# A change to a kernel

A Trainium2 kernel in raw Bass. Each change is traced through the code before it is run; then its result is given, and at the end why.

## The inputs

The reference program's inputs, by name, type and shape:

~~~text
x: float32 [8, 256, 256]
ctx_2048: float32 [8, 64, 256]
mask_Bx1xSxS2_ff0: float32 [8, 1, 256, 64]
mask_BxS2_ik0: int32 [8, 64]
L0_xattn_Wq: float32 [256, 256]
L0_xattn_bq: float32 [256]
L0_xattn_Wk: float32 [256, 64]
L0_xattn_bk: float32 [64]
L0_xattn_Wv: float32 [256, 64]
L0_xattn_bv: float32 [64]
L0_xattn_Wo: float32 [256, 256]
L0_xattn_bo: float32 [256]
L0_xattn_gamma: float32 [256]
L0_xattn_beta: float32 [256]
L1_xattn_q_w: float32 [256, 256]
L1_xattn_q_b: float32 [256]
L1_xattn_kv_w: float32 [256, 512]
L1_xattn_kv_b: float32 [512]
L1_xattn_out_w: float32 [256, 256]
L1_xattn_out_b: float32 [256]
L1_xattn_postnorm_w: float32 [256]
L1_xattn_mlp_w1: float32 [256, 1024]
L1_xattn_mlp_b1: float32 [1024]
L1_xattn_mlp_w2: float32 [1024, 256]
L1_xattn_mlp_b2: float32 [256]
L2_xattn_w_q: float32 [256, 256]
L2_xattn_w_k: float32 [256, 256]
L2_xattn_w_v: float32 [256, 256]
L2_xattn_w_o: float32 [256, 256]
L2_xattn_alpha: float32 []
L3_xattn_ln1_scale: float32 [256]
L3_xattn_ln1_offset: float32 [256]
L3_xattn_wq1: float32 [256, 2048]
L3_xattn_bq1: float32 [2048]
L3_xattn_wk1: float32 [256, 2048]
L3_xattn_bk1: float32 [2048]
L3_xattn_wv1: float32 [256, 2048]
L3_xattn_bv1: float32 [2048]
L3_xattn_wo1: float32 [2048, 256]
L3_xattn_bo1: float32 [256]
L3_xattn_bias_k1: float32 [1, 1, 16, 128]
L3_xattn_bias_v1: float32 [1, 1, 16, 128]
L3_xattn_ln2_scale: float32 [256]
L3_xattn_ln2_offset: float32 [256]
L3_xattn_wq2: float32 [256, 2048]
L3_xattn_bq2: float32 [2048]
L3_xattn_wk2: float32 [256, 2048]
L3_xattn_bk2: float32 [2048]
L3_xattn_wv2: float32 [256, 2048]
L3_xattn_bv2: float32 [2048]
L3_xattn_wo2: float32 [2048, 256]
L3_xattn_bo2: float32 [256]
L3_xattn_bias_k2: float32 [1, 1, 16, 128]
L3_xattn_bias_v2: float32 [1, 1, 16, 128]
L3_xattn_ln_mlp_scale: float32 [256]
L3_xattn_ln_mlp_offset: float32 [256]
L3_xattn_w_fc1: float32 [256, 1024]
L3_xattn_b_fc1: float32 [1024]
L3_xattn_w_fc2: float32 [1024, 256]
L3_xattn_b_fc2: float32 [256]
~~~

## The kernel

This version passes the check below. Parts that the changes do not touch are left out, as marked.

~~~python
from contextlib import ExitStack
import numpy as np
import concourse.bass as bass
from concourse import mybir
F32 = mybir.dt.float32
I32 = mybir.dt.int32
F32R = mybir.dt.float32r
BF16 = mybir.dt.bfloat16
ALU = mybir.AluOpType
ACT = mybir.ActivationFunctionType
X = mybir.AxisListType.X
PARTS = ((0, 0), (0, 1), (1, 0))
# ... lines 13 to 18 left out
P = 128
D = 256
KT = D // P
B = 8
# ... lines 23 to 32 left out
H1, D1 = 16, 16
QUADS, PIECES, UNITS = H1 // 4, 5, 2 * H1
# ... lines 35 to 38 left out
F = 1024
FT = F // P
CH = 512
# ... lines 42 to 64 left out
class Steps:
    def __init__(self, sem, name, steps):
        self.sem, self.steps, self.per, self.k = sem(name), list(steps), len(steps), 0
        assert len(set(self.steps)) == self.per, name
    def now(self, i, step):
        return (i + 1) * self.per + (self.steps.index(step) + 1)
    def prev(self, i, step):
        return i * self.per + (self.steps.index(step) + 1)
    def end(self, iterations):
        return (iterations + 1) * self.per
    def did(self, step):
        assert self.steps[self.k % self.per] == step, (step, self.steps[self.k % self.per])
        self.k += 1
        return 1
class Tally:
    def __init__(self, sem, name, per, owned):
        self.sem, self.per, self.seed = sem(name), per, per + 1
# ... lines 82 to 88 left out
        self.sem, self.per, self.seed = earlier.sem, per, earlier.end(iterations)
# ... lines 90 to 94 left out
def build(nc, io, out):
    ctx = ExitStack()
    with ctx:
# ... lines 98 to 101 left out
        ps = ctx.enter_context(nc.psum_tensor("ps", [P, 8, 512], F32))
# ... lines 103 to 109 left out
        def const(name, k=0):
            return cst[:, CONST[name][0] + k:CONST[name][0] + k + 1]
# ... lines 112 to 130 left out
        vc1 = sb("vc1", [P, B, H1, D1 + 1], where=attn01)
# ... lines 132 to 138 left out
        ones = sb("ones", [P, P], where=l0)
# ... lines 140 to 184 left out
        def mlp_tiles(m, raw_a, raw_b, where):
            part = lambda name, shape: [sb(f"{name}{m}_{c}", shape, F32R, where=where) for c in ("high", "low")]
            if m == 3:
                wa, h_high = part("wa", [P, KT, F]), sb("hid3_high", [P, FT, CH], F32R, where=where)
                wb, h_low = sb("wb3", [P, FT, 2, D], F32R, where=where), sb("hid3_low", [P, FT, CH], F32R, where=where)
                return dict(raw_a=raw_a, raw_b=raw_b, wa=wa, wb=wb, h=[h_high, h_low],
                            hf=[sb(f"hidf3_{t}", [P, CH], where=where) for t in range(2)],
# ... lines 192 to 197 left out
        m1 = mlp_tiles(1, xT[:, 0, :].rearrange("p (k f) -> p k f", k=KT), xT[:, 1, :].rearrange("p (f d) -> p f d", f=FT), mlp1)
# ... lines 199 to 242 left out
        m3 = mlp_tiles(3, bun_m3[:, 0:KT * F].rearrange("p (k f) -> p k f", k=KT),
                       bun_m3[:, KT * F:].rearrange("p (f d) -> p f d", f=FT), fin)
# ... lines 245 to 247 left out
        mvm = [sb(f"mvm{t}", [P, 4], where=fin) for t in range(QC)]
        fin.close()
        dma_x, dma_xT0, dma_xT, dma_c, dma_rowv, dma_w0, dma_w1, dma_w2, dma_m, dma_mi, dma_k, dma_m1, dma_m3 = [
# ... lines 251 to 258 stand in the diff
            return {k: Tally(sem, f"{stage}_{k}", n, owned) for k, n in per.items()}
        def counting_on(stage, **names):
            return {k: LaterTally(stage[name], B, 1) for k, name in names.items()}
        own_pe, own_act, own_dve, own_pool = [], [], [], []
        E0 = tallies("l0_pe", own_pe, q=1, scores=4, turned_a=4, turned_b=4, values=4, heads=4, heads_turned=2, projected=2, normed_turned=2)
        A0 = tallies("l0_act", own_act, q_high=1, heads_out=4, weights=4, high=4, heads_turned=2, normed_turned=2, normalised=2)
        D0t = tallies("l0_dve", own_dve, q_low=1, masked=4, maxima=4, inverse=2, heads=2, sums=2, stats=2,
                      mean=2, eps=2, normed=2)
        G0s = tallies("l0_pool", own_pool, k_high=1, k_low=1, shifted=4, root=2, scaled=2, rows=2, bias=2)
        E1 = tallies("l1_pe", own_pe, k_ctx=1, q=1, k=1, v=1, scores=UNITS, max_turned=1, pieces=QUADS * PIECES, heads=QUADS,
                     heads_back=2, heads_turned=1, projected=1, normed_turned=1)
        A1 = tallies("l1_act", own_act, q=1, k=1, q_high=1, k_high=1, v=1, max_high=1, weights=QUADS * PIECES, heads=QUADS,
                     heads_turned=1, normed_turned=1, k_ctx=1, k_ctx_high=1)
        D1t = tallies("l1_dve", own_dve, maxima=UNITS, max_low=1, inverse=2, heads=2, sums=1, squares=2,
                      mean=1, normed=1)
        G1 = tallies("l1_pool", own_pool, k_ctx_rest=1, k_ctx_mid=1, k_ctx_low=1, rows=2, values_zero=2, values_ones=2, q_rest=1, k_rest=1, q_mid=1, k_mid=1, q_low=1, k_low=1, values=1,
# ... lines 275 to 278 left out
        dma_max = sem("loaded_maxima")
        def mlp_counts(earlier, iterations, **names):
            return {k: LaterTally(earlier[name], 1 if name.startswith("k_ctx") else iterations, per)
# ... lines 282 to 290 stand in the diff
                          (DM, dict(h_low=FT, wa_low=4, wb_high=4, x_high=1, stats=QC, mean=QC, eps=QC, normed=QC, first=QC, rows=QC)),
                          (GM, dict(x_low=1, wb_low=4, root=QC, xb=QC))):
            turns = lambda k: 1 if k in ("wa_high", "wa_low", "wb_high", "wb_low") else NCH
            of.append({k: LaterTally(of[0][k], turns(k) if k not in ("turned", "xc", "stats", "mean", "eps", "normed", "root") else 0, per)
                       for k, per in steps.items()})
        AM[1]["wb_high"] = Tally(sem, "mlp3_act_wb_high", 4, own_act)
        GM[1]["wa_low"] = Tally(sem, "mlp3_pool_wa_low", 4, own_pool)
        E2 = mlp_counts(E1, B, keys=("q", 1), keys_q=("k", 1), values=("v", 1), values_out=("max_turned", 2), turned=("pieces", 1),
                        scores=("heads_turned", 1), weights_turned=("projected", 1), out=("normed_turned", 1))
        A2 = mlp_counts(A1, B, keys=("q", 1), keys_q=("k", 1), values=("k_high", 1), values_out=("v", 2), turned=("max_high", 1),
                        weights=("normed_turned", 1), weights_turned=("k_ctx_high", 1))
        D2 = mlp_counts(G1, B, maxima=("q_rest", 1), shift=("k_rest", 1), sum=("q_mid", 1), inverse=("k_mid", 1), rows=("mask", 1))
        EH = counting_on(E0, keys="q", values="scores", scores="turned_a", out="heads", rest="projected")
        DH = counting_on(D0t, out="q_low", offset="masked", centred="normed", small="maxima", bias_sum="eps", differences="mean",
                         ctx_low="stats", scaled="sums")
        DH.update(tallies("heads_dve", own_dve, keys=1, values=1))
# ... lines 307 to 311 left out
        E3 = tallies("attn_pe", own_pe, normed=2, scores=2, turned_a=2, turned_b=2, out=2)
        D3t = tallies("attn_dve", own_dve, stats=2, mean=2, eps=2, normed=2, max=2, floor=2, shifted=2, sum=2, inverse=2, rows=2)
        A3 = tallies("attn_act", own_act, normed=2, weights=2, copied_a=2, copied_b=2)
        G3 = tallies("attn_pool", own_pool, root=2, bias=2, weights=2)
# ... lines 316 to 384 left out
        def _(sp):
            sp.dma_start(cT[:, :, :], io["ctxT"]).then_inc(dma_c, 16)
            sp.dma_start(w0[:, :], io["w0"]).then_inc(dma_w0, 16)
            sp.dma_start(cst[:, :], io["const"]).then_inc(dma_k, 16)
# ... lines 389 to 398 left out
            def wait(t, i, k=0):
                sp.wait_ge(t.sem, t.at(i, k))
                settle(sp)
            def rows1(tiles):
                for t in tiles:
                    sp.dma_start(qs1[t][MASK_ROW:MASK_ROW + 1, :, :], oz1[0:H1, 0:S]).then_inc(dma_stack[t], 16)
                    sp.dma_start(ks1[t][MASK_ROW:MASK_ROW + 1, :, 0:S], oz1[2 * H1:3 * H1, 0:S]).then_inc(dma_stack[t], 16)
                    sp.dma_start(ks1[t][MAX_ROW:MAX_ROW + 2, :, :], oz1[0:2 * H1, :]).then_inc(dma_stack[t], 16)
# ... lines 407 to 417 left out
            def load1(i):
# ... lines 419 to 423 left out
                for n, (a, b) in enumerate(STACKED):
                    rows = slice(n * D1, (n + 1) * D1)
                    for o, d, c in ((qs1, q_parts, a), (ks1, k_parts, b)):
                        sp.dma_start(o[i % 3][rows, :, :].rearrange("d h n -> d (h n)"),
                                     d[i, KT * c:KT * (c + 1), :, :].rearrange("k (d h) n -> (k d) (h n)", h=H1)).then_inc(dma_stack[i % 3], 16)
            def load_maxima1(i):
                wait(A1["max_high"], i)
                wait(D1t["max_low"], i)
# ... lines 432 to 454 left out
            sp.dma_start(m1["raw_a"], io["m1a"]).then_inc(dma_m1, 16)
            sp.dma_start(m1["raw_b"], io["m1b"]).then_inc(dma_m1, 16)
# ... lines 457 to 462 left out
            for m in range(2 * H3):
# ... lines 464 to 466 left out
                sp.dma_start(bun[m % BUNS], io[f"heads{m // H3}"][m % H3, :, :]).then_inc(dma_bun[m % BUNS], 16)
# ... lines 468 to 471 left out
            sp.dma_start(m3["raw_a"], io["m3a"]).then_inc(dma_m3, 16)
            sp.dma_start(m3["raw_b"], io["m3b"]).then_inc(dma_m3, 16)
            for i in range(NCH):
                for t in range(QC):
                    wait(DM[1]["rows"], i, t)
# ... lines 477 to 479 left out
        def _(pe):
# ... lines 481 to 491 left out
            last.then_inc(ppe.sem, ppe.did("k0"))
            pe.wait_ge(dma_k, 32)
            pe.wait_ge(dma_xT0, 16)
            def wait(t, i, k=0):
                pe.wait_ge(t.sem, t.at(i, k))
# ... lines 497 to 503 left out
            def values_all0():
# ... lines 505 to 510 left out
                last.then_inc(ppe.sem, ppe.did("v0"))
# ... lines 512 to 517 left out
            def scores0(i, u):
                t, hf = u // 2, u % 2
# ... lines 520 to 523 left out
                if i == 0 and u == 1:
                    pe.wait_ge(pdv.sem, pdv.now(0, "k0_rest"))
# ... lines 526 to 551 left out
            def heads0(i, k):
                wait(A0["heads_out"], i, k)
                if k % 2 == 0:
                    wait(D0t["heads"], i, k // 2 - 1)
                for c in range(2):
                    last = tr(ps[:, 6, (2 * (k % 2) + c) * P:(2 * (k % 2) + c + 1) * P], oT0[k % 2][:, c * P:(c + 1) * P], ident)
                last.then_inc(E0["heads"].sem, 1)
# ... lines 559 to 565 left out
            def heads_turned0(i, c):
                wait(D0t["heads"], i, c)
# ... lines 568 to 578 left out
            def project1(i, name, bank):
                for half in range(2):
                    for kt in range(KT):
                        x = xT[:, kt, i * S:(i + 1) * S]
                        lhs, rhs = ((x[:, half * P:(half + 1) * P], wt(w1, W1, "wv")[:, kt, :]) if name == "v" else
                                    (wt(w1, W1, "w" + name)[:, kt, half * P:(half + 1) * P], x))
                        last = mm(ps[:, bank, half * S:(half + 1) * S], lhs, rhs, start=kt == 0, stop=kt == KT - 1)
# ... lines 586 to 590 left out
            def values_ctx1(half):
                wait(A1["q"], half)
                wait(A1["k"], half)
                for b in range(half * B // 2, (half + 1) * B // 2):
                    for hf in range(2):
                        for kt in range(KT):
# ... lines 597 to 604 stand in the diff
                        wait(D0t["q_low"], 0)
                        pe.wait_ge(dma_xT, 16)
                    elif i:
                        wait(D0t["sums"], i - 2, 0)
# ... lines 609 to 619 left out
                elif step == "V":
                    if i == k == 0:
                        pe.wait_ge(pdv.sem, pdv.now(0, "v0"))
# ... lines 623 to 625 left out
                elif step == "B":
                    heads0(i, k)
                    if i == B - 1 and k == 3:
                        values_ctx1(0)
                elif step == "H":
                    heads_turned0(i, k)
                elif step == "P":
                    projected0(i, k)
                    if i == B - 1 and k == 1:
                        values_ctx1(1)
                elif step == "N":
                    normed_turned0(i, k)
            def unit1(i, u):
                if u == 0:
                    pe.wait_ge(dma_stack[i % 3], 3 * 16 + STACK_DMAS * 16 * (i // 3 + 1))
# ... lines 641 to 647 stand in the diff
            def piece1(i, p):
                g, r = p // PIECES, p % PIECES
# ... lines 650 to 656 stand in the diff
                    h = 4 * g + r
                    for c in range(2):
                        last = mm(ps[:, bank, c * S:(c + 1) * S], k[:, h, c * P:(c + 1) * P], q[:, h, :], start=True, stop=True)
# ... lines 660 to 665 left out
            def values1(i, g):
                pT = pT1[(QUADS * i + g) % 2]
                wait(A1["heads"], i, g - 1)
# ... lines 669 to 677 left out
                last.then_inc(E1["heads"].sem, 1)
            def heads_back1(i, t):
                wait(A1["heads"], i, QUADS - 1)
# ... lines 681 to 695 left out
            def maxima_turned1(i):
                wait(A1["v"], i)
                wait(D1t["maxima"], i, UNITS - 1)
                tr(ps[0:QT_B * H1, 7, 0:P], nm1[i % 2][:, :, :].rearrange("p t h -> p (t h)"), ident
                   ).then_inc(E1["max_turned"].sem, 1)
            def mlp_turn(i, t, bank=None):
                wait(DM[1]["normed"], i, t)
                wait(AM[1]["xc"], i, t - (2 if bank is None else 1))
# ... lines 704 to 707 left out
            def mlp_up(m, w, i, f):
                if m == 0 and i >= 2 and f < 2:
                    wait(*((A2["weights_turned"], D2["rows"])[f], (i - 1) * QC - 1))
                wait(AM[m]["gelu"], i, f - 2)
                if f == 0:
                    wait(DM[m]["x_high"], i)
                    wait(GM[m]["x_low"], i)
                if i == 0 and f % 2 == 0:
                    wait(AM[m]["wa_high"], 0, f // 2)
                    wait((GM if m else DM)[m]["wa_low"], 0, f // 2)
# ... lines 718 to 722 left out
            def move2(move, k):
# ... lines 724 to 748 left out
                elif move == "X":
                    wait(DM[0]["rows"], k // QC, k % QC)
# ... lines 751 to 763 left out
                elif move == "T":
                    wait(A2["weights"], k)
                    wait(A2["weights_turned"], k - 1)
                    wait(AM[0]["gelu"], min(k // QC + 1, NCH - 1), FT - 1)
# ... lines 768 to 772 left out
            def mlp_down(m, w, i, first):
                tiles = (first, first + 1)
                for t in tiles:
                    wait(DM[m]["rows"], i, t - QC)
                for f in range(FT):
                    if first == 0:
                        wait(DM[m]["h_low"], i, f)
                    if i == 0 and first == 0 and f % 2 == 0:
                        wait((AM if m else DM)[m]["wb_high"], 0, f // 2)
# ... lines 782 to 802 left out
            for n in SLOTS:
                for move, i, k in slot(n):
# ... lines 805 to 810 left out
                    elif move == "Q":
                        if in_range(n):
                            wait(D1t["max_low"], n)
# ... lines 814 to 816 left out
                    elif move == "K":
# ... lines 818 to 820 left out
                        if in_range(n - 2):
                            wait(D1t["sums"], n - 2)
# ... lines 823 to 825 left out
                    elif move == "N":
                        if in_range(n + 3):
                            wait(A1["q"], n + 3)
                        elif in_range(n):
                            wait(D1t["max_low"], n)
                        wait(D1t["normed"], i)
                        turn_rows1("normed_turned", n1, 7)
                    elif move == "B0":
                        if in_range(n + 3):
                            wait(A1["k"], n + 3)
                        elif in_range(n - 2):
                            wait(D1t["sums"], n - 2)
# ... lines 838 to 844 left out
                    elif move == "T":
                        wait(D1t["heads"], i, 1)
                        turn_rows1("heads_turned", ao1, 6)
                    elif move == "W":
                        if in_range(n - 1):
                            wait(D1t["heads"], n - 1, 1)
# ... lines 851 to 865 left out
            pe.wait_ge(D1t["normed"].sem, D1t["normed"].end(B))
# ... lines 867 to 899 left out
            def bias_row(a):
                wait(DH["bias_sum"], (a + 1) * H3 - 1)
                mm(ps[:, 3, 0:D], const("minus_half").broadcast_to([P, P]), vs3[:, :], start=True, stop=True).then_inc(EH["rest"].sem, 1)
# ... lines 903 to 937 left out
            def attend(a):
                def wait(t, i, k):
                    pe.wait_ge(t.sem, t.at(i, k + a * B * t.per))
                def turn_normed(i, k, first=False):
# ... lines 942 to 946 left out
                    else:
                        for move, tile in feed(a, i, k - 4) if k >= 4 else feed(a, i - 1, k - 2):
                            if move == "T":
                                pe.wait_ge(AM[1]["xc"].sem, AM[1]["xc"].at(0, tile))
# ... lines 951 to 972 left out
                def rows_out(i, k, half):
                    o = ps[:, 7, 0:D]
                    wait(A3["copied_" + "ab"[half]], i, k)
# ... lines 976 to 1013 left out
            mlp_products(1, m3)
        @block.scalar
        def _(act):
# ... lines 1017 to 1022 left out
            def wait(t, i, k=0):
                act.wait_ge(t.sem, t.at(i, k))
            act.dma_start(mask0[:, :, :], io["mask0"].rearrange("b o (t p) k -> p (b o t) k", p=P)).then_inc(dma_m, 16)
            act.wait_ge(dma_k, 32)
            copy(ri0[:, 0:1], const("parity"))
            def keys_ctx1():
                act.wait_ge(dma_xT, 16)
                wait(E1["k_ctx"], 0)
# ... lines 1031 to 1036 stand in the diff
                act.wait_ge(pdv.sem, pdv.now(0, "k0"))
                for j in range(4):
                    last = copy(kbd[:, 1, 1:B, j * SC:(j + 1) * SC], ps[:, 3, SC:].rearrange("p (b k) -> p b k", k=SC),
                                bk0[:, 1, j:j + 1], const("quarter", j))
# ... lines 1041 to 1047 left out
            def own1(i, kind, bank):
                wait(E1[kind], i)
                if i:
                    wait(G1[f"{kind}_low"], i - 1)
                for mt in range(KT):
                    last = copy(t1[kind][:, mt, :], ps[:, bank, mt * S:(mt + 1) * S], bias=pvec(f"L1_b{kind}", mt))
                last.then_inc(A1[kind].sem, 1)
                wait(A1[kind], i)
                if i >= 2:
                    act.wait_ge(dma_part[i % 2], 32 * (i // 2))
                copy(pt1[kind][i % 2][:, 0, :, :], t1[kind][:, :, :]).then_inc(A1[f"{kind}_high"].sem, 1)
# ... lines 1059 to 1061 left out
            def turned0(i, u):
                wait(E0["values"], i, u - 2)
                for half, name in ((0, "a"), (1, "b")):
# ... lines 1065 to 1067 left out
            def heads_out0(i, u):
                wait(E0["values"], i, u)
                wait(E0["heads"], i, u - 2)
# ... lines 1071 to 1088 left out
            for step, i, k in steps0("Q1 O0 R-2 C1 N-2 H-1 O1 E2 C2 R-1 E3 O2 N-1 C3 H0 E4 O3 E5 C4"):
                if step == "Q":
                    queries0(i)
                    if i == 0:
                        keys_rest0()
# ... lines 1094 to 1106 stand in the diff
                    normed0(i, k)
                elif step == "H":
                    heads_columns0(i, k)
                    if i == B - 1 and k == 1:
                        own1(1, "q", 2)
                        own1(1, "k", 3)
            def weights1(i, p):
# ... lines 1114 to 1116 left out
                if quad >= 2:
                    wait(E1["heads"], i, g - 2)
                exp(pT1[quad % 2][r][:, :], ps[:, 2 + (QUADS * PIECES * i + p) % 3, :], scale=SCALE1).then_inc(A1["weights"].sem, 1)
            def heads1(i, g):
                wait(E1["heads"], i, g)
                if i and g == 0:
                    wait(E1["heads_back"], i - 1, 1)
                copy(oT1[:, g, :], ps[:, 5, 0:S]).then_inc(A1["heads"].sem, 1)
# ... lines 1125 to 1129 left out
            def values1(i):
                wait(E1["v"], i)
                if i >= 2:
                    wait(E1["heads"], i - 2, QUADS - 1)
# ... lines 1134 to 1137 left out
            def maxima_high1(i):
# ... lines 1139 to 1141 left out
                copy(mp1[:, 0, :], ps[0:QT_B * H1, 7, 0:P]).then_inc(A1["max_high"].sem, 1)
            def mlp_columns(i, t, bank=None):
# ... lines 1144 to 1148 left out
                last.then_inc(AM[1]["xc"].sem, 1)
# ... lines 1150 to 1180 left out
            def mlp_weights(m, w, n):
                cols = slice(n * F // 4, (n + 1) * F // 4)
                copy(w["wa"][0][:, :, cols], w["raw_a"][:, :, cols]).then_inc(AM[m]["wa_high"].sem, 1)
            def mlp_down_high(n):
                f = slice(2 * n, 2 * n + 2)
                copy(m3["wb"][:, f, 0, :], m3["raw_b"][:, f, :]).then_inc(AM[1]["wb_high"].sem, 1)
            def mlp_hidden(m, w, i, f, func):
                wait(EM[m]["up"], i, f)
                wait(DM[m]["h_low"], i, f - 2)
                nc.scalar.activation(w["hf"][f % 2][:, :], ps[:, f % 2, :], func, bias=fvec(m, f)
                                     ).then_inc(AM[m]["gelu"].sem, 1)
                wait(EM[m]["down"], i, -1)
                wait(AM[m]["gelu"], i, f)
                copy(w["h"][0][:, f, :], w["hf"][f % 2][:, :]).then_inc(AM[m]["h_high"].sem, 1)
# ... lines 1195 to 1264 left out
            act.wait_ge(D1t["normed"].sem, D1t["normed"].end(B))
# ... lines 1266 to 1299 left out
            def attend(a):
                def wait(t, i, k):
                    act.wait_ge(t.sem, t.at(i, k + a * B * t.per))
# ... lines 1303 to 1315 left out
                def batch(i, left=NQ, first=False):
                    for k in range(2):
# ... lines 1318 to 1329 left out
                        for move, n in feed(a, i, k):
                            if move == "X":
                                act.wait_ge(AM[1]["xc"].sem, AM[1]["xc"].at(0, QC - 1))
                                copy(m3["x"][0][0][:, :, :], xc3[:, :, :]).then_inc(DM[1]["x_high"].sem, 1)
# ... lines 1334 to 1355 left out
        def _(dve):
# ... lines 1357 to 1361 left out
            def step(s, i, name, ins):
                ins.then_inc(s.sem, s.did(name))
                dve.wait_ge(s.sem, s.now(i, name))
            step(pdv, 0, "ones", v.memset(ones[:, :], 1.0))
# ... lines 1366 to 1368 left out
            last.then_inc(pdv.sem, pdv.did("b0"))
            dve.wait_ge(ppe.sem, ppe.now(0, "k0"))
            def keys0(mt, j, batches):
                return v.tensor_scalar(kbd[:, mt, batches, j * SC:(j + 1) * SC], ps[:, 2 + mt, :].rearrange("p (b k) -> p b k", b=B)[:, batches, :],
                                       pvec("L0_bk", mt), const("quarter", j), ALU.add, ALU.mult)
            for mt in range(KT):
                for j in range(4):
                    last = keys0(mt, j, slice(0, 1))
            last.then_inc(pdv.sem, pdv.did("k0"))
            for j in range(4):
                last = keys0(0, j, slice(1, B))
            last.then_inc(pdv.sem, pdv.did("k0_rest"))
            def values0():
                dve.wait_ge(ppe.sem, ppe.now(0, "v0"))
                dve.wait_ge(ppo.sem, ppo.now(0, "zeros"))
                for hf in range(2):
                    v.tensor_scalar(vbd[:, :, hf, 0:D0], ps[:, 6, :].rearrange("p (g d) -> p g d", d=D0),
                                    const("half", hf), None, ALU.mult)
                    last = v.tensor_scalar(vbd[:, :, hf, D0:D0 + 1], ones[:, 0:B * G0].unsqueeze(2), const("half", hf), None, ALU.mult)
# ... lines 1388 to 1404 stand in the diff
                ins.then_inc(t.sem, 1)
                dve.wait_ge(t.sem, t.at(i, k))
            def queries0(i):
                wait(A0["q_high"], i)
                for mt in range(KT):
                    last = v.scalar_tensor_tensor(qp0[1][:, mt, :], ps[:, 7, mt * S:(mt + 1) * S], pvec("L0_bq", mt),
                                                  qp0[0][:, mt, :].bitcast(F32), ALU.add, ALU.subtract)
                last.then_inc(D0t["q_low"].sem, 1)
            def maxima0(i, u):
                t, hf = u // 2, u % 2
# ... lines 1415 to 1417 left out
                own(D0t["masked"], i, u, v.tensor_tensor(
                    p, ps[:, 2 * hf:2 * hf + 2, :].rearrange("p j (h k) -> p (j h) k", k=SC),
                    mask0[:, bass.ds(2 * i + t, 1), :].broadcast_to([P, H0 // 2, SC]), ALU.add))
                v.tensor_reduce(mx0[u][:, :], p, X, ALU.max).then_inc(D0t["maxima"].sem, 1)
# ... lines 1422 to 1434 left out
            def heads0(i, c):
                wait(E0["heads"], i, 2 * c + 1)
                av = ps[:, 6, :].rearrange("p (h d) -> p h d", d=2 * D0)
                own(D0t["inverse"], i, c, v.reciprocal(ri0[:, :].unsqueeze(2), av[:, :, D0:D0 + 1]))
                wait(E0["heads_turned"], i, c - 1)
                for kt in range(KT):
                    last = v.tensor_tensor(
                        ao0[:, kt * P:(kt + 1) * P].rearrange("p (j h d) -> p j h d", j=4, h=4),
                        av[:, :, 0:D0].rearrange("p (j k h) d -> p j k h d", j=4, k=2)[:, :, kt],
                        ri0[:, :].rearrange("p (j k h) -> p j k h", j=4, k=2)[:, :, kt].unsqueeze(3).broadcast_to([P, 4, 4, D0]),
                        ALU.mult)
                last.then_inc(D0t["heads"].sem, 1)
            for step, i, k in steps0("N-2 Q1 H-1 M4 Y-1 H0 N-1 M5 M6 Y0 M7"):
                if step == "Q":
                    queries0(i)
                    if i == 0:
                        dve.wait_ge(dma_m, 16)
                elif step == "M":
# ... lines 1453 to 1463 stand in the diff
                    normed0(i, k)
            def maxima1(i, u):
                h, t = u // 2, u % 2
# ... lines 1467 to 1469 left out
                v.tensor_reduce(nm1[i % 2][:, t, h:h + 1], ps[:, u % 2, 0:KEYS1], X, ALU.max, negate=True
                                ).then_inc(D1t["maxima"].sem, 1)
            def heads_out1(i, t):
                wait(E1["heads_back"], i, t)
                av = ps[:, 6 + t, :].rearrange("p (h d) -> p h d", h=H1)
                own(D1t["inverse"], i, t, v.reciprocal(ri1[:, t, :].unsqueeze(2), av[:, :, D1:D1 + 1]))
                if i:
                    wait(E1["heads_turned"], i - 1)
                v.tensor_tensor(ao1[:, t, :].rearrange("p (h d) -> p h d", h=H1), av[:, :, 0:D1],
                                ri1[:, t, :].unsqueeze(2).broadcast_to([P, H1, D1]), ALU.mult).then_inc(D1t["heads"].sem, 1)
            def residual1(i):
                wait(E1["projected"], i)
                wait(G1["bias"], i)
                own(D1t["sums"], i, 0, v.tensor_tensor(y1[:, :, :], ps[:, 6, :].rearrange("p (t n) -> p t n", t=QT_B), xb1[:, :, :],
                                                       ALU.add))
                for t in range(QT_B):
                    own(D1t["squares"], i, t, v.tensor_tensor_reduce(sq1[:, :], y1[:, t, :], y1[:, t, :], 1.0, 0.0, ALU.mult,
                                                                     ALU.add, ms1[:, 0, t:t + 1]))
                v.tensor_scalar(ms1[:, 1, :], ms1[:, 0, :], 1.0 / D, EPS1, ALU.mult, ALU.add).then_inc(D1t["mean"].sem, 1)
            def normed1(i):
# ... lines 1490 to 1494 left out
                last.then_inc(D1t["normed"].sem, 1)
            def maxima_low1(i):
                wait(A1["max_high"], i)
                v.tensor_tensor(mp1[:, 1, :], ps[0:QT_B * H1, 7, 0:P], mp1[:, 0, :], ALU.subtract).then_inc(D1t["max_low"].sem, 1)
            def mlp_stats(i, t):
# ... lines 1500 to 1504 left out
                v.tensor_scalar(mv[:, 2:3], mv[:, 1:2], EPS3, None, ALU.add).then_inc(DM[1]["eps"].sem, 1)
            def mlp_normed(i, t):
# ... lines 1507 to 1509 left out
                v.tensor_scalar(hnm[t % 2][:, :], xr[:, i * QC + t, :], mv[:, 0:1], mv[:, 3:4], ALU.subtract, ALU.mult
                                ).then_inc(DM[1]["normed"].sem, 1)
            def mlp_input_high(m, w, i):
                if m:
                    wait(AM[1]["xc"], i, QC - 1)
                wait(EM[m]["up"], i - 1, -1)
                x = xc3[:, :, :] if m else nT[:, :, i * CH:(i + 1) * CH]
                v.tensor_copy(w["x"][i % 2][0][:, :, :], x).then_inc(DM[m]["x_high"].sem, 1)
            def move2(move, k):
                sm = sm2[k % 2]
                if move == "m":
# ... lines 1521 to 1523 left out
                    own(D2["maxima"], k, 0, v.tensor_reduce(sm[:, 3:4], ps[:, 7, 0:SC], X, ALU.max, negate=True))
# ... lines 1525 to 1533 left out
            def mlp_up_low(m, w, n):
                cols = slice(n * F // 4, (n + 1) * F // 4)
                wait(AM[m]["wa_high"], 0, n)
                v.tensor_tensor(w["wa"][1][:, :, cols], w["raw_a"][:, :, cols], w["wa"][0][:, :, cols].bitcast(F32), ALU.subtract
                                ).then_inc(DM[m]["wa_low"].sem, 1)
# ... lines 1539 to 1554 stand in the diff
                            mlp_stats(1, f)
                    if i + 1 < NCH:
                        mlp_input_high(m, w, i + 1)
                    for t in range(QC):
                        for h in range(0 if m or t % 2 else STEPS2 // 2):
                            for move, k in step2(i, STEPS2 // 2 * (t // 2) + h):
                                move2(move, k)
                            if i == 1 and t and h == 2:
                                context_low(0)
                            elif i == 2 and h == 6 - t:
                                head_columns(t // 2)
                                if t == 0:
                                    head_bias(0)
                        rows = xr[:, i * QC + t, :]
                        wait(EM[m]["down"], i, t)
                        wait(GM[m]["xb"], i, t)
                        own(DM[m]["first"], i, t, v.tensor_tensor(rows, ps[:, 2 + t, 0:D], w["xb"][t % 2][:, :], ALU.add))
                        v.tensor_tensor(rows, ps[:, 2 + t, D:2 * D], rows, ALU.add).then_inc(DM[m]["rows"].sem, 1)
                        if m and i + 2 < NCH:
                            mlp_stats(i + 2, t)
            def own_low(m, name, k, bank, parts):
                wait(AH["own_high"], m, k)
                v.scalar_tensor_tensor(parts[1][:, :], ps[:, bank, :], db3[m % 2][:, k:k + 1], parts[0][:, :].bitcast(F32),
                                       ALU.add, ALU.subtract).then_inc(DH[name].sem, 1)
            def head_columns(m):
# ... lines 1580 to 1583 left out
                v.tensor_tensor(db3[m % 2][:, :], w[:, SPLIT:SPLIT + 2], w[:, SPLIT + 2:SPLIT + 4], ALU.subtract
# ... lines 1585 to 1593 left out
                v.tensor_scalar(w[:, WQ + 1:WQ + D], w[:, WQ + 1:WQ + D], w[:, WQ + D:WQ + D + 1], None, ALU.subtract
# ... lines 1595 to 1602 left out
                    v.tensor_scalar(vs3[:, :], w[:, WO:SPLIT], w[:, SPLIT + 3:SPLIT + 4], None, ALU.mult
                                    ).then_inc(DH["bias_sum"].sem, 1)
            def context_low(a):
# ... lines 1606 to 1612 stand in the diff
                    for t in (A0["normed_turned"], G0s["rows"], E0["normed_turned"]):
                        dve.wait_ge(t.sem, t.end(B))
                for move, i, k in slot(n):
# ... lines 1616 to 1622 stand in the diff
                        heads_out1(i, int(move == "b1"))
                    elif move == "j":
                        residual1(i)
                    elif move == "r":
                        normed1(i)
# ... lines 1628 to 1638 stand in the diff
                if h == 2:
                    own_low(0, "keys", 0, 2, kh)
                elif h == 4:
                    own_low(0, "values", 1, 3, vh)
# ... lines 1643 to 1667 left out
                def wait(t, i, k):
                    dve.wait_ge(t.sem, t.at(i, k + a * B * t.per))
# ... lines 1670 to 1752 left out
            for a in range(2):
                if a == 1:
                    dve.wait_ge(E3["out"].sem, attn_end(E3["out"], 0))
                    dve.wait_ge(G3["bias"].sem, attn_end(G3["bias"], 0))
# ... lines 1757 to 1763 stand in the diff
            for s in [ppo]:
                pool.sem_inc(s.sem, s.per)
            for s in own_pool:
                pool.sem_inc(s.sem, s.seed)
            g.memset(vbd[:, :, :, :], 0.0).then_inc(ppo.sem, ppo.did("zeros"))
            pool.wait_ge(dma_k, 32)
            def root(dst, src):
                return g.tensor_tensor(dst, src, const("minus_half"), ALU.pow)
            def xq(i, t):
                return xr[:, bass.ds(2 * i + t, 1), :].rearrange("p o n -> p (o n)")
            def wait(t, i, k=0):
                pool.wait_ge(t.sem, t.at(i, k))
# ... lines 1776 to 1779 left out
            def parts1(i, kind):
                x, parts = t1[kind][:, :, :], pt1[kind][i % 2]
                wait(A1[f"{kind}_high"], i)
                alone1(G1[f"{kind}_rest"], i, 0, g.tensor_tensor(x, x, parts[:, 0, :, :], ALU.subtract))
                alone1(G1[f"{kind}_mid"], i, 0, g.tensor_copy(parts[:, 1, :, :], x))
                g.tensor_tensor(parts[:, 2, :, :], x, parts[:, 1, :, :], ALU.subtract).then_inc(G1[f"{kind}_low"].sem, 1)
            def keys0(i):
# ... lines 1787 to 1792 left out
                g.tensor_tensor(kp0[1][:, :, :], k, kp0[0][:, :, :].bitcast(F32), ALU.subtract).then_inc(G0s["k_low"].sem, 1)
            def shift0(i, u):
                wait(D0t["maxima"], i, u)
                p = p0[u][:, :].rearrange("p (h k) -> p h k", k=SC)
                g.tensor_tensor(p, p, mx0[u][:, :].unsqueeze(2).broadcast_to([P, H0 // 2, SC]), ALU.subtract).then_inc(G0s["shifted"].sem, 1)
            def keys_ctx1(part):
                if part == 0:
                    wait(A1["k_ctx_high"], 0)
                    g.tensor_tensor(tc1[:, :, :], tc1[:, :, :], pc1[:, 0, :, :], ALU.subtract).then_inc(G1["k_ctx_rest"].sem, 1)
# ... lines 1802 to 1805 left out
                else:
                    wait(G1["k_ctx_mid"], 0)
                    settle(pool)
                    g.tensor_tensor(pc1[:, 2, :, :], tc1[:, :, :], pc1[:, 1, :, :], ALU.subtract).then_inc(G1["k_ctx_low"].sem, 1)
# ... lines 1810 to 1823 left out
            def mask_row1(i, *own_work):
# ... lines 1825 to 1828 left out
                alone1(G1["mask"], i, 0, g.tensor_copy(
                    ks1[i % 3][MASK_ROW:MASK_ROW + 1, :, S:KEYS1],
                    mask1[MASK_ROW:MASK_ROW + 1, i * SC:(i + 1) * SC].unsqueeze(1).broadcast_to([1, H1, SC])))
            pool.wait_ge(pdv.sem, pdv.now(0, "k0"))
            for step, i, k in steps0("R-2 G-4 K1 M2 X0 G-3 M3 R-1 M4 M5 X1"):
                if step == "K":
                    if i == 1:
                        pool.wait_ge(pdv.sem, pdv.now(0, "k0_rest"))
                        pool.wait_ge(act_k0_rest, 1)
                    keys0(i)
                    if 1 <= i <= 3:
# ... lines 1840 to 1848 stand in the diff
                        alone1(G1["rows"], 0, 1, g.memset(oz1[2 * H1:3 * H1, :], 0.0))
                elif step == "R":
                    root0(i, k)
                    for early, at in ((0, B - 2), (1, B - 1)):
                        if i == at and k == 1:
# ... lines 1854 to 1857 left out
                            if early == 0:
                                pool.wait_ge(pdv.sem, pdv.now(0, "m1"))
                                mask_row1(0, G1["k_low"], 0)
# ... lines 1861 to 1872 stand in the diff
                    wait(D1t["sums"], i - 1)
                g.tensor_tensor(xb1[:, :, :], xr[:, QT_B * i:QT_B * (i + 1), :], prow("L1_bo").unsqueeze(1).broadcast_to([P, QT_B, D]),
                                ALU.add).then_inc(G1["bias"].sem, 1)
            def root1(i):
                wait(D1t["mean"], i)
                g.tensor_tensor(ms1[:, 2, :], ms1[:, 1, :], const("minus_half").broadcast_to([P, QT_B]), ALU.pow
# ... lines 1879 to 1881 left out
            for t in range(2):
# ... lines 1883 to 1885 left out
                alone1(G1["values_ones"], 0, t, g.memset(vt1[t][:, 0:2, :, D1:D1 + 1], 1.0))
            def mlp_root(i, t):
                wait(DM[1]["eps"], i, t)
                root(mvm[t][:, 3:4], mvm[t][:, 2:3]).then_inc(GM[1]["root"].sem, 1)
            def mlp_input_low(m, w, i):
                wait(DM[m]["x_high"], i)
                high, low = w["x"][i % 2]
                x = xc3[:, :, :] if m else nT[:, :, i * CH:(i + 1) * CH]
                g.tensor_tensor(low[:, :, :], x, high[:, :, :].bitcast(F32), ALU.subtract).then_inc(GM[m]["x_low"].sem, 1)
            def mlp_up_low(n):
                cols = slice(n * F // 4, (n + 1) * F // 4)
                wait(AM[1]["wa_high"], 0, n)
                g.tensor_tensor(m3["wa"][1][:, :, cols], m3["raw_a"][:, :, cols], m3["wa"][0][:, :, cols].bitcast(F32), ALU.subtract
                                ).then_inc(GM[1]["wa_low"].sem, 1)
            def mlp_down_low(m, w, n):
                f = slice(2 * n, 2 * n + 2)
                wait((AM if m else DM)[m]["wb_high"], 0, n)
                g.tensor_tensor(w["wb"][:, f, 1, :], w["raw_b"][:, f, :], w["wb"][:, f, 0, :].bitcast(F32), ALU.subtract
                                ).then_inc(GM[m]["wb_low"].sem, 1)
            def low(m, part):
                wait(AH["rounded"], m, part)
                cols = slice(0, FIRST) if part == 0 else slice(FIRST, SPLIT)
# ... lines 1908 to 1916 stand in the diff
                            if m and i + 1 < NCH:
                                for k in range(QC):
                                    mlp_root(i + 1, k)
# ... lines 1920 to 1924 left out
                        wait(DM[m]["rows"], i, t - 2)
                        g.tensor_tensor(w["xb"][t % 2][:, :], xr[:, i * QC + t, :], prow(bias), ALU.add).then_inc(GM[m]["xb"].sem, 1)
            for n in SLOTS:
# ... lines 1928 to 1932 left out
                if in_range(n + 1):
                    values1(n + 1)
                if in_range(n + 2):
# ... lines 1936 to 1941 stand in the diff
            pool.wait_ge(D1t["normed"].sem, D1t["normed"].end(B))
            pool.wait_ge(A1["normed_turned"].sem, A1["normed_turned"].end(B))
            mlp_low(0, m1, "L1_b2")
# ... lines 1945 to 1949 left out
            def attend(a):
                def wait(t, i, k):
                    pool.wait_ge(t.sem, t.at(i, k + a * B * t.per))
# ... lines 1953 to 1955 left out
                def weights(i, k):
# ... lines 1957 to 1959 left out
                    g.tensor_tensor(pn3[t][:, :, :], p3[t][:, :, 0:SC], sm3[t][:, :].unsqueeze(2).broadcast_to([P, H3, SC]), ALU.mult
# ... lines 1961 to 2015 left out
def kernel(**inputs):
# ... lines 2017 to 2027 left out
    const = np.concatenate([
        np.eye(P, dtype=f), (rows[:, None] // D0 % 4 == np.arange(4)).astype(f) * f(SCALE0),
# ... lines 2030 to 2042 left out
    def heads(n):
# ... lines 2044 to 2080 left out
~~~

## The check

Each version is built for the chip and then run in the instruction-level simulator with its race detector on. The run must end, and the outputs must be finite and agree with the reference within bounds. A version can fail by a data race, a semaphore race, a deadlock, NaN or inf, wrong values, a read of memory that it has not written, or a refusal by the build. The simulator fills memory that was never written with NaN and refuses most reads of bytes that still belong to an earlier tile.

## Change 1, to the kernel above

~~~diff
--- before.py
+++ after.py
@@ -251,8 +251,8 @@
             sem(f"loaded_{n}") for n in ("x", "xT_first", "xT", "ctx", "row_vectors", "w0", "w1", "w2", "masks", "mask_row", "consts", "mlp1", "mlp3")]
         dma_bun = [sem(f"loaded_heads_{t}") for t in range(BUNS)]
         dma_out = sem("stored_out")
-        ppe = Steps(sem, "prep_pe", ["k0", "v0", "v1"])
-        pdv = Steps(sem, "prep_dve", ["ones", "b0", "k0", "k0_rest", "v0", "m1", "v1"])
+        ppe = Steps(sem, "prep_pe", ["k0", "v0", "v1a", "v1b"])
+        pdv = Steps(sem, "prep_dve", ["ones", "b0", "k0", "k0_rest", "v0", "m1", "v1a", "v1b"])
         act_k0_rest = sem("l0_act_keys_rest")
         ppo = Steps(sem, "prep_pool", ["zeros"])
         def tallies(stage, owned, **per):
@@ -282,9 +282,9 @@
                     for k, (name, per) in names.items()}
         EM = [mlp_counts(E1, B, up=("scores", FT), down=("heads", QC), turned=("heads_back", QC))]
         AM = [mlp_counts(A1, B, gelu=("weights", FT), h_high=("heads", FT), xc=("heads_turned", QC), wa_high=("q_high", 4))]
-        DM = [mlp_counts(D1t, B, h_low=("maxima", FT), wb_high=("squares", 4),
+        DM = [mlp_counts(D1t, B, h_low=("maxima", FT),
                          stats=("heads", QC), mean=("mean", QC), eps=("normed", QC), normed=("max_low", QC))]
-        DM[0].update(tallies("mlp1_dve", own_dve, wa_low=4, x_high=1))
+        DM[0].update(tallies("mlp1_dve", own_dve, wa_low=4, x_high=1, wb_high=4))
         DM[0].update(mlp_counts(G1, B, first=("k_ctx_rest", QC), rows=("k_ctx_mid", QC)))
         GM = [mlp_counts(G1, B, x_low=("q_low", 1), wb_low=("k_low", 4), root=("root", QC), xb=("bias", QC))]
         for of, steps in ((EM, dict(up=FT, down=QC, turned=QC)), (AM, dict(gelu=FT, h_high=FT, xc=QC, wa_high=4)),
@@ -597,8 +597,8 @@
                             last = mm(ps[HALF * hf:HALF * (hf + 1), b // 2, (b % 2) * D:(b % 2 + 1) * D],
                                       cT[:, kt, b * SC:(b + 1) * SC], wt(w1, W1, "wv")[:, kt, :],
                                       start=kt == 0, stop=kt == KT - 1)
-                if half:
-                    last.then_inc(ppe.sem, ppe.did("v1"))
+                name = ("v1a", "v1b")[half]
+                last.then_inc(ppe.sem, ppe.did(name))
             for step, i, k in steps0("T1 N-2 S4 V1 H-1 S5 P-1 B0 B1 T2 S6 V2 N-1 T3 H0 S7 V3 P0 T4 Q2 B2 V4 B3"):
                 if step == "Q":
                     if i == 1:
@@ -641,7 +641,7 @@
                     wait(G1["mask"], i)
                 wait(D1t["maxima"], i, u - 2)
                 if i == 0 and u < 2:
-                    pe.wait_ge(pdv.sem, pdv.now(0, "v1"))
+                    pe.wait_ge(pdv.sem, pdv.now(0, "v1a"))
                 h, t = u // 2, u % 2
                 mm(ps[:, u % 2, 0:KEYS1], qs1[i % 3][0:MASK_ROW + 1, h, t * P:(t + 1) * P], ks1[i % 3][0:MASK_ROW + 1, h, :],
                    start=True, stop=True).then_inc(E1["scores"].sem, 1)
@@ -650,7 +650,7 @@
                 if p == 0:
                     pe.wait_ge(dma_max, 64 * (i + 1))
                     if i == 0:
-                        pe.wait_ge(pdv.sem, pdv.now(0, "v1"))
+                        pe.wait_ge(pdv.sem, pdv.now(0, "v1b"))
                 wait(A1["weights"], i, p - 3)
                 bank, q, k = 2 + (QUADS * PIECES * i + p) % 3, qs1[i % 3], ks1[i % 3]
                 if r < 4:
@@ -1031,6 +1031,7 @@
                 for mt in range(KT):
                     last = copy(tc1[:, mt, :], ps[:, 4 + mt, :], bias=pvec("L1_bk", mt))
                 last.then_inc(A1["k_ctx"].sem, 1)
+            def keys_ctx_high1():
                 wait(A1["k_ctx"], 0)
                 copy(pc1[:, 0, :, :], tc1[:, :, :]).then_inc(A1["k_ctx_high"].sem, 1)
             def keys_rest0():
@@ -1094,13 +1095,15 @@
                         keys_ctx1()
                 elif step == "C":
                     turned0(i, k)
+                    if i == B - 1 and k == 2:
+                        own1(0, "q", 0)
+                        own1(0, "k", 1)
                 elif step == "E":
                     weights0(i, k)
+                    if i == 0 and k == 1:
+                        keys_ctx_high1()
                 elif step == "O":
                     heads_out0(i, k)
-                    if i == B - 1 and k == 1:
-                        own1(0, "q", 0)
-                        own1(0, "k", 1)
                 elif step == "N":
                     normed_columns0(i, k)
                 elif step == "R":
@@ -1388,17 +1391,19 @@
                 last.then_inc(pdv.sem, pdv.did("v0"))
             def mask_row0():
                 v.tensor_scalar(mask1[:, :], maski[:, :], 0.0, MASKED, ALU.is_equal, ALU.mult).then_inc(pdv.sem, pdv.did("m1"))
-            def values_ctx1():
-                dve.wait_ge(ppe.sem, ppe.now(0, "v1"))
+            def values_ctx1(half):
+                name = ("v1a", "v1b")[half]
+                dve.wait_ge(ppe.sem, ppe.now(0, name))
+                batches = slice(half * B // 2, (half + 1) * B // 2)
                 for e in range(2):
-                    heads = vc1[:, :, :, :].rearrange("p b (g e r) d -> p (b g) e r d", e=2, r=2)[:, :, e]
+                    heads = vc1[:, batches, :, :].rearrange("p b (g e r) d -> p (b g) e r d", e=2, r=2)[:, :, e]
                     v.tensor_scalar(heads[:, :, :, D1:D1 + 1],
-                                    const("half", e).unsqueeze(2).unsqueeze(3).broadcast_to([P, B * H1 // 4, 2, 1]),
+                                    const("half", e).unsqueeze(2).unsqueeze(3).broadcast_to([P, B * H1 // 8, 2, 1]),
                                     1.0, None, ALU.mult)
                     last = v.tensor_scalar(heads[:, :, :, 0:D1],
-                                           ps[:, 0:4, :].rearrange("p k (g e r d) -> p (k g) e r d", e=2, r=2, d=D1)[:, :, e],
+                                           ps[:, 2 * half:2 * half + 2, :].rearrange("p k (g e r d) -> p (k g) e r d", e=2, r=2, d=D1)[:, :, e],
                                            const("half", e), None, ALU.mult)
-                last.then_inc(pdv.sem, pdv.did("v1"))
+                last.then_inc(pdv.sem, pdv.did(name))
             def wait(t, i, k=0):
                 dve.wait_ge(t.sem, t.at(i, k))
             def own(t, i, k, ins):
@@ -1453,11 +1458,13 @@
                     maxima0(i, k)
                     if i == 0 and k == 1:
                         values0()
-                    if i == 0 and k == 3:
+                    if i == 2 and k == 3:
                         dve.wait_ge(dma_mi, 16)
                         mask_row0()
                 elif step == "H":
                     heads0(i, k)
+                    if i == B - 1 and k == 1:
+                        values_ctx1(0)
                 elif step == "Y":
                     sums0(i, k)
                 elif step == "N":
@@ -1539,16 +1546,14 @@
             def mlp_down_high(m, w, n):
                 f = slice(2 * n, 2 * n + 2)
                 v.tensor_copy(w["wb"][:, f, 0, :], w["raw_b"][:, f, :]).then_inc(DM[m]["wb_high"].sem, 1)
-            def mlp_rows(m, w, loaded):
-                if m == 0:
-                    dve.wait_ge(loaded, 32)
-                    for n in range(4):
-                        mlp_down_high(m, w, n)
+            def mlp_hidden_low(m, w, i, f):
+                wait(AM[m]["h_high"], i, f)
+                v.tensor_tensor(w["h"][1][:, f, :], w["hf"][f % 2][:, :], w["h"][0][:, f, :].bitcast(F32), ALU.subtract
+                                ).then_inc(DM[m]["h_low"].sem, 1)
+            def mlp_rows(m, w, done=0):
                 for i in range(NCH):
-                    for f in range(FT):
-                        wait(AM[m]["h_high"], i, f)
-                        v.tensor_tensor(w["h"][1][:, f, :], w["hf"][f % 2][:, :], w["h"][0][:, f, :].bitcast(F32), ALU.subtract
-                                        ).then_inc(DM[m]["h_low"].sem, 1)
+                    for f in range(0 if i else done, FT):
+                        mlp_hidden_low(m, w, i, f)
                         if m and i + 1 < NCH and 2 <= f < 2 + QC:
                             mlp_normed(i + 1, f - 2)
                         if m and i == 0 and f < QC:
@@ -1606,7 +1611,7 @@
                 dve.wait_ge(dma_ln, 16 * (a + 1))
                 wait(AH["ctx_high"], a)
                 v.tensor_tensor(cp3[1][:, :, :], cT[:, :, :], cp3[0][:, :, :].bitcast(F32), ALU.subtract).then_inc(DH["ctx_low"].sem, 1)
-            values_ctx1()
+            values_ctx1(1)
             dve.wait_ge(dma_rowv, 48)
             for n in SLOTS:
                 if n == SLOTS[1]:
@@ -1616,7 +1621,8 @@
                     if n == B and move == "b0":
                         dve.wait_ge(E1["heads"].sem, E1["heads"].end(B))
                         mlp_input_high(0, m1, 0)
-                        mlp_up_low(0, m1, 0)
+                    elif n == B and move == "j":
+                        mlp_hidden_low(0, m1, 0, 0)
                     if move == "U":
                         maxima1(i, k)
                     elif move in ("b0", "b1"):
@@ -1628,11 +1634,15 @@
                     elif move == "m":
                         maxima_low1(i)
                     if n == B and move == "b1":
+                        mlp_up_low(0, m1, 0)
                         mlp_up_low(0, m1, 1)
+                        for q in range(4):
+                            mlp_down_high(0, m1, q)
                     elif n == B and move == "r":
+                        mlp_hidden_low(0, m1, 0, 1)
                         mlp_up_low(0, m1, 2)
                         mlp_up_low(0, m1, 3)
-            mlp_rows(0, m1, dma_m1)
+            mlp_rows(0, m1, 2)
             for h in range(TAIL2):
                 for move, k in step2(NCH, h):
                     move2(move, k)
@@ -1757,7 +1767,7 @@
                     dve.wait_ge(A3["copied_b"].sem, attn_end(A3["copied_b"], 0))
                 attend(a)
             dve.wait_ge(E3["out"].sem, attn_end(E3["out"], 1))
-            mlp_rows(1, m3, dma_m3)
+            mlp_rows(1, m3)
         @block.gpsimd
         def _(pool):
             g = nc.gpsimd
@@ -1840,9 +1850,6 @@
                         keys_ctx1(i - 1)
                 elif step == "M":
                     shift0(i, k)
-                    if i == 0 and k == 1:
-                        pool.wait_ge(dma_x, 16)
-                        pool.wait_ge(dma_rowv, 48)
                     if i == B - 1 and k == 2:
                         settle(pool)
                         alone1(G1["rows"], 0, 0, g.memset(oz1[0:2 * H1, :], 1.0))
@@ -1861,12 +1868,15 @@
                 elif step == "G":
                     rows0(i, k)
                 elif step == "X":
+                    if i == k == 0:
+                        pool.wait_ge(dma_x, 16)
+                        pool.wait_ge(dma_rowv, 48)
                     bias0(i, k)
             def values1(i):
                 if i >= 2:
                     wait(E1["heads"], i - 2, QUADS - 1)
                 else:
-                    pool.wait_ge(pdv.sem, pdv.now(0, "v1"))
+                    pool.wait_ge(pdv.sem, pdv.now(0, "v1b"))
                 g.tensor_copy(vt1[i % 2][:, 2, :, 0:D1 + 1], vc1[:, i, :, :]).then_inc(G1["values"].sem, 1)
             def bias1(i):
                 if i:
@@ -1908,9 +1918,6 @@
                 g.tensor_tensor(wl3[m % 2][:, cols], bun[m % BUNS][:, cols], wh3[m % 2][:, cols].bitcast(F32), ALU.subtract
                                 ).then_inc(GH["low"].sem, 1)
             def mlp_low(m, w, bias):
-                if m == 0:
-                    for n in range(4):
-                        mlp_down_low(m, w, n)
                 for i in range(NCH):
                     for t in range(QC):
                         if t == 2:
@@ -1936,6 +1943,8 @@
                     mask_row1(n + 2, G1["values"], n + 1) if in_range(n + 1) else mask_row1(n + 2, G1["k_low"], n + 3)
                 if n == B:
                     mlp_input_low(0, m1, 0)
+                    for q in range(4):
+                        mlp_down_low(0, m1, q)
                 if in_range(n - 1):
                     root1(n - 1)
             pool.wait_ge(E1["normed_turned"].sem, E1["normed_turned"].end(B))
~~~

### Trace

1. Hunks in order.
 - `ppe`, `pdv`: "v1" becomes "v1a","v1b".
 - `DM[0]["wb_high"]` leaves the `D1t["squares"]` semaphore for its own tally of 4.
 - PE `values_ctx1`: increments after each half (banks 0-1, then 2-3).
 - `unit1` waits v1a, `piece1` waits v1b.
 - Act: `keys_ctx_high1` split off and called at E(0,1); `own1(0,..)` moves from O(7,1) to C(7,2).
 - DVE: `values_ctx1(half)`, with half 0 called at H(7,1); `mask_row0` moves from M(0,3) to M(2,3).
 - DVE: `mlp_hidden_low` is factored out; `mlp_rows` loses the load wait and the `mlp_down_high` calls; slot B gets weight splits after b1 and hidden splits around j and r.
 - Pool: waits on `dma_x` and `dma_rowv` move to X(0,0); `values1` waits v1b; `mlp_down_low` moves into slot B.

2. Are the Steps in order? On PE: k0, v0, then `values_ctx1(0)` after B(7,3), then `values_ctx1(1)` after P(7,1), giving v1a, v1b. On DVE: ones, b0, k0, k0_rest, then v0 at M(0,1), m1 at M(2,3), v1a at H(7,1), v1b after the loop. This matches the list, so the assertion in `did` holds. Pool first needs m1 at R(6,1), long after M(2,3). No printed line still names "v1".

3. Shapes of the DVE half. `batches` is 0:4 or 4:8. The view "p (b g) e r d" has g = 16/4 = 4, so b·g = 16; the broadcast count is 8·16//8 = 16. In PSUM two banks of 512 with e·r·d = 64 give 8 groups per bank, 16 in all. PE put batch b in bank b//2 at column (b%2)·256, so batches 0-3 are in banks 0-1 and 4-7 in banks 2-3. `2*half:2*half+2` selects those. Each tensor_scalar has one PSUM tensor input, which is legal for VectorE.

4. Can anything overwrite banks 0-3 too early? `unit1` at i=0, u=0 or 1 writes bank 0 or 1 after v1a, whose DVE reads of banks 0-1 are done. u=2 waits `maxima` 0, after that. `piece1` at p=0 starts at bank 2 after v1b; p=1 and p=2 follow on the same PE queue. With PE writing banks 2-3 for half 1 while DVE reads 0-1, the banks differ, so the Trainium skill's PSUM collision rule (same bank and quadrant) is not met. PE half 0 waits `A1["q"]`,0 and `A1["k"]`,0, so Act has left banks 0-1.

5. Does the earlier v1a wait close a cycle? DVE H(7,1) already waits `E0["heads"]` 7,3, which is B(7,3); PE's next work is half 0, needing `own1(0)` on Act at C(7,2). C(7,2) needs T(7,2), which stands after B1 and before B2 in PE's list and needs E(7,2), which precedes C2. PE does not need `own1(0)` before B3 in printed lines. Pool waits for `q_high` 0 around R(6,1); by then M2 and M3 of batch 7 are issued and `root0` of 6,1 precedes. T(7,2) needs nothing later from Pool. No cycle here.

6. `vc1` readers: `values1(0)` and `values1(1)` on Pool wait v1b, which covers both halves because DVE increments in program order and v1b is attached to the last write. For i>=2, `E1["heads"]` follows. The v1a writes come before the old position by only the tail of DVE's layer-0 loop. `vc1` was already written before the SLOTS[1] waits on the other engines' layer-0 ends, so it cannot share bytes with their late layer-0 tiles under the old ordering; sharing with a late DVE tile cannot be excluded from printed lines, but "attn01" is a separate scope from "l0".

7. Keys of the context. In Act's list Q1 means batch i+1, so Q(0) falls in the prologue, and the diff context puts `keys_ctx1()` under `if i == 0`. E5 in the prologue is E(0,1), later than Q(0). `pc1[:,0]` is then written once and `k_ctx_high` incremented. Pool reads it from K(1), in the following iteration. E(0,1) needs Pool's M(0,1), which is in the prologue before K(1), so neither waits on the other backwards.

8. Pool load waits. X(0,0) is the first `bias0`, reading `xr` and row vectors. K, M and the R, G steps ahead of it belong to keys, shifts or earlier batches; R and G of batch 0 come in iteration 1 or at its edge, after X(0,0) in program order. Nothing printed reads these loads earlier.

9. The `wb_high` semaphore. At slot B the squares of batch 7 happen in j, after b1, so sharing would have miscounted; the fresh tally avoids it. It goes through `own_dve`, which DVE seeds. The DM[1] dict still names `wb_high=4` with turns 1 and takes `of[0]["wb_high"]`, which the update provides before that loop. `h_low` uses the maxima semaphore; the maxima of batch 7 belong to slot 6, before slot B.

10. Is `raw_b` loaded when `mlp_down_high` reads it without `dve.wait_ge(loaded, 32)`? It follows `mlp_up_low(0, m1, 0)`, which waits `AM[0]["wa_high"]`. Both loads add 16 to `dma_m1`; the skill says an intermediate count does not tell which bytes landed, so only 32 makes Act's read of `raw_a` sound. Act's wait is in left-out lines; since the passing code's Act read of `raw_a` must be ordered, 32 is implied, and it covers `raw_b` transitively.

11. Pool in slot B: `mlp_input_low` then four `mlp_down_low`, waiting on DVE after b1, then `root1(7)`. DVE reaches b1 without `root1(7)`. Next, j waits `G1["bias"]`,7; `bias1` must be in the left-out lines at the top of Pool's slot, since nothing after it calls it. `mean` 7 comes from j, then Pool's root, then r. `wb_low` uses `k_low`'s semaphore, whose layer-1 increments finished in earlier slots.

12. DVE before j waits `h_high` (0,0): Act gelu, PE `mlp_up` f=0, needing `x_high` (before b0), `x_low` (Pool), `wa_high` and `wa_low` 0 (now after b1). Would PE issue f=0 before DVE's b1 can run, or only after `normed` end? Either gives a deadlock. PE's and Act's slot-B lines are left out. Hints: the old code split x and `wa` 0 inside slot B, and the gelus for f=0 and f=1 need no `h_low` (f-2 is negative), fitting two early hidden blocks. At r, f=1 is taken after `normed1`, so it holds up neither. Printed lines show no cycle.

13. Then `mlp_rows(0, m1, 2)` starts i=0 at f=2 and i=1 at 0: each `h_low` count occurs once, in order 0,1,2. For m=3 `done=0` is unchanged, and its former `dma_m3` argument was unused when m was 1.

14. Early writes to m1's `wb` and low hidden tiles: their overlap with layer-1 tiles depends on left-out allocation. `wa` of the same mlp1 scope was already written in slot B, which points to free space.

15. Weighing: no printed line fails. The riskiest new access is DVE's early `mlp_hidden_low(0, m1, 0, 0)`, ordered by `wait(AM[m]["h_high"], i, f)`; the remaining risk is a hang through the hidden placement of PE's first `mlp_up`, then aliasing of `wb`. The forecast is a pass.

Verdict before the run: it passes the check (chance of passing: 72 in 100).

### Result

The version passed the check. It also gave the right result on a Trainium2 chip.

## Why change 1 passed

A near version deadlocked:

~~~text
DeadlockException: Deadlock detected!
simulate(): machine quiescent with 8 timeline(s) still parked — deadlock:
  Core 0: ACT waits for PL, PL waits for ACT.
  Core 0: ACT is stuck at I-7893 (Activation, kernel.py:1020): l0_pool_shifted (Sem149) is 7 and must be >= 8. PL I-14102 (TensorTensor, kernel.py:1807) would add 1, but comes 1 instruction after I-14100, where PL is stuck; 93 more instructions would add to it.
  Core 0: PL is stuck at I-14100 (TensorTensor, kernel.py:1811): l1_act_k_ctx_high (Sem177) is 2 and must be >= 3. ACT I-7902 (Activation, kernel.py:1018) would add 1, but comes 5 instructions after I-7893, where ACT is stuck; 16 more instructions would add to it.
[cut]
~~~

From that version to this one:

~~~diff
--- before.py
+++ after.py
@@ -1101,5 +1101,5 @@
                 elif step == "E":
                     weights0(i, k)
-                    if i == 0 and k == 3:
+                    if i == 0 and k == 1:
                         keys_ctx_high1()
                 elif step == "O":
~~~

The easiest place to break is the split-off `keys_ctx_high1`, because Act and Pool wait on each other around it. Pool's list starts its batch-0 trip with `K1`, batch 1. There `keys_ctx1(0)` runs `wait(A1["k_ctx_high"], 0)` before `M2`, the shift of (0,2). Act's E(0,2) needs that shift. E(0,1) needs only Pool's M(0,1), issued as `M5` in the prologue. So `if i == 0 and k == 1:` puts the copy after work Pool has already passed and before E(0,2).

The near version has `k == 3`. Its message fits exactly. `l0_pool_shifted` has seed 4 + 1 = 5, stands at 7 after two shifts, and needs 8 for (0,2), the add of PL I-14102. Pool is at I-14100, with `l1_act_k_ctx_high` at its seed 2 and needing 3. Act's I-7902 would add it, but stands behind the stuck I-7893. Each queue issues in order, so neither moves. The rule comes from the code's queue order and wait values, and the message confirms it. The new version's pass, in the simulator and on a chip, fits this order. The near version was not run on a chip.

The trace in hindsight. The forecast was right. Step 7 decided it: E(0,1) "needs Pool's M(0,1), which is in the prologue before K(1)", the exact pair that the near version breaks.

Step 8 is false in "R and G of batch 0 come in iteration 1 or at its edge": `R-2` and `R-1` do fall in trip 1, but `G-4` and `G-3`, at two per batch, give batch 0 in trip 2. Its conclusion stands, since X(0,0) is in trip 0. Step 3 is false in "Each tensor_scalar has one PSUM tensor input": the one that writes column `D1` reads only `const("half", e)` from SBUF, and only the other reads `ps`. Both are legal, so the step's conclusion stands.

Steps 10, 11, 12 and 14 rested on left-out lines: Act's load wait, the call of `bias1`, PE's slot-B order and the allocation. The pass settles the hang doubt of step 12 and, for the simulator, the aliasing doubts of steps 6 and 14. The last step ranked `mlp_hidden_low` riskiest; the run that failed concerns step 7's place.

To carry over. When a signalling instruction is moved later in one in-order queue, list the consumer's wait in its own queue and check that no instruction ahead of the new place needs work that stands behind that wait, using real step indices and seeds.
